# A change to a kernel

A Trainium2 kernel in raw Bass. Each change is traced through the code before it is run; then its result is given, and at the end why.

## The inputs

The reference program's inputs, by name, type and shape:

~~~text
L0_attn_u: float32 [2, 512, 256]
L0_attn_in_proj_kernel: float32 [256, 1288]
L0_attn_conv1d_weight: float32 [768, 4]
L0_attn_conv1d_bias: float32 [768]
L0_attn_dt_bias: float32 [8]
L0_attn_A_log: float32 [8]
L0_attn_D: float32 [8]
L0_attn_norm_weight: float32 [512]
L0_attn_out_proj_kernel: float32 [512, 256]
L0_ffn_in_gamma: float32 [256]
L0_ffn_in_beta: float32 [256]
L0_ffn_agg_w: float32 [256, 256]
L0_ffn_agg_b: float32 [256]
L0_ffn_pn_gamma: float32 [256]
L0_ffn_pn_beta: float32 [256]
L0_ffn_d1_w: float32 [256, 1024]
L0_ffn_d1_b: float32 [1024]
L0_ffn_d2_w: float32 [1024, 256]
L0_ffn_d2_b: float32 [256]
L0_ffn_bc_w: float32 [256, 256]
L0_ffn_bc_b: float32 [256]
L0_ffn_gate_w: float32 [256, 256]
L0_ffn_gate_b: float32 [256]
L0_ffn_out_gamma: float32 [256]
L0_ffn_out_beta: float32 [256]
~~~

## The kernel

This version passes the check below. Parts that the changes do not touch are left out, as marked.

~~~python
from contextlib import ExitStack
import concourse.bass as bass
from concourse import mybir
F32 = mybir.dt.float32
BF16 = mybir.dt.bfloat16
AX = mybir.AxisListType
ALU = mybir.AluOpType
ACT = mybir.ActivationFunctionType
P = 128
def macaron_program(nc: bass.Bass, a, out):
    NB, L, D = a["u"].shape
    KT = D // P
    NT = NB * L // P
    NC = L // P
    DI, CW = a["out_proj"].shape[0], a["conv_w"].shape[1]
    NH = a["D"].shape[0]
    HD = DI // NH
# ... lines 18 to 20 left out
    H = a["d1_w"].shape[1]
    HT = H // P
    STEPS = 4
    PAIRS = NT // 2
    LAST = [NC * (b + 1) - 1 for b in range(NB)]
    ORDER = LAST + [i for i in range(NT) if i not in LAST]
    EPS_LN, EPS_FFN = 1e-5, 1e-6
    with ExitStack() as ctx:
        def sb(name, shape, dt=F32):
            return ctx.enter_context(nc.sbuf_tensor(name, shape, dt))
        def sem(name):
            return ctx.enter_context(nc.semaphore(name))
# ... lines 33 to 36 left out
        bank = [x[:, :] for x in banks]
        x_sb = [sb(f"x{n}", [P, NT, D]) for n in range(3)]
        x_sb.append(x_sb[0])
        xn = sb("xn", [P, NT, D])
        xnT = sb("xnT", [P, KT, NT * P])
        ident = sb("ident", [P, P])
        ones = sb("ones", [P, P])
        avg = sb("avg", [P, P])
        tri = sb("tri", [P, P])
        after = sb("after", [P, P])
# ... lines 47 to 50 left out
        w_gate = sb("w_gate", [P, KT, D])
        w_agg = sb("w_agg", [P, KT, D])
        w_bc = sb("w_bc", [P, KT, D])
        w_d1 = sb("w_d1", [P, 3, KT, H], BF16)
        w_d2 = sb("w_d2", [P, 3, HT, D], BF16)
        conv_w = sb("conv_w", [P, CT, CW])
        row_gate_b = sb("row_gate_b", [1, D])
        gam = sb("gam", [P, D])
        bet = sb("bet", [P, D])
        head_par = sb("head_par", [P, 3, NH])
        ROWS = [("in_gamma", KT), ("in_beta", KT), ("agg_b", KT), ("pn_gamma", KT), ("pn_beta", KT),
                ("d2_b", KT), ("d1_b", HT), ("norm_w", XT), ("conv_b", CT), ("bc_b", KT)]
        row_at, n_rows = {}, 0
        for name, n in ROWS:
            row_at[name] = (n_rows, n)
            n_rows += n
        rows = sb("rows", [n_rows, P])
        cols = sb("cols", [P, n_rows])
        def col(name):
# ... lines 70 to 97 stand in the diff
        lastT = sb("lastT", [P, KT, NB])
        lastg = sb("lastg", [P, KT, NB])
        th = sb("th", [P, 2 * (STEPS + 1), KT, NB])
# ... lines 101 to 103 left out
        TC = NB + 2
# ... lines 105 to 107 left out
        hp = sb("hp", [P, HT, 3, NB], BF16)
        hrest = sb("hrest", [P, HT, NB])
# ... lines 110 to 124 left out
        hr = sb("hr", [P, HT, NB])
        hb = sb("hb", [P, HT, NB])
        hg = sb("hg", [P, HT, NB])
        c1 = sb("c1", [P, HT])
        cv = sb("cv", [P, 3, L])
        flat_cv = cv[:, :, :].rearrange("p t n -> p (t n)")
        uT = flat_cv[:, 0:2 * DI].rearrange("p (s t n) -> p s t n", s=2, n=P)
        usq = flat_cv[:, 2 * DI:3 * DI]
# ... lines 133 to 140 stand in the diff
        dte = sb("dte", [P, NT, NH])
        dtl = sb("dtl", [P, NT, NH])
        dt = sb("dt", [P, NT, NH])
# ... lines 144 to 151 left out
        R = sb("R", [P, 2, NH, P])
        E = sb("E", [P, 2, NH, P])
        M = E
# ... lines 155 to 161 left out
        S_first = x_sb[0][:, :, :].rearrange("p t n -> p (t n)").rearrange("p (s n) -> p s n", n=DI)
        yo = sb("yo", [P, 2, DI])
        Sd = yo
        yd = sb("yd", [P, 2, DI])
# ... lines 166 to 177 stand in the diff
        last_ps, last_mid, last_done, agg_ps, th_done, consts16 = map(
            sem, "last_ps last_mid last_done agg_ps th_done consts16".split())
        tg_done, t_hi, t_left, t_mid, t_lo, mean_ps, mu_done, dc_done, sq_done, var_ps, vs_done, rs_done = map(
            sem, "tg_done t_hi t_left t_mid t_lo mean_ps mu_done dc_done sq_done var_ps vs_done rs_done".split())
        gW_done, c1_done, mgW_done, h_ps, hs_done, hc_done, hr_done, hb_done, gelu_done, h_hi, h_left, h_mid, h_lo = map(
            sem, "gW_done c1_done mgW_done h_ps hs_done hc_done hr_done hb_done gelu_done h_hi h_left h_mid h_lo".split())
        d2_ps, thb_done, dsum_done, bcol_ps, bcol_done, b_hi, b_left, b_mid, b_lo, bdiag_done, bc_ps = map(
            sem, "d2_ps thb_done dsum_done bcol_ps bcol_done b_hi b_left b_mid b_lo bdiag_done bc_ps".split())
        ob_done, o_done, og_done, xb_done, x_done = map(sem, "ob_done o_done og_done xb_done x_done".split())
        dt_ps, dt_v, dt_n, dt_e, dt_l, dt_done, ea_done, dA_done, cs_ps, cs_done, rest_done, exps_done, wd_done = map(
            sem, "dt_ps dt_v dt_n dt_e dt_l dt_done ea_done dA_done cs_ps cs_done rest_done exps_done wd_done".split())
        proj_ps, tap0_done, conv_done, xc_done, z_ps, sz_done = map(
            sem, "proj_ps tap0_done conv_done xc_done z_ps sz_done".split())
        R_done, seg_ready, E_done, M_done, G_ps, GT_done, Bt_ps, Bt_done = map(
            sem, "R_done seg_ready E_done M_done G_ps GT_done Bt_ps Bt_done".split())
        xt_ps, xt_done, xdt_done, xw_done, xD_done, st_ps, Sd_done, S_done = map(
            sem, "xt_ps xt_done xdt_done xw_done xD_done st_ps Sd_done S_done".split())
        y_ps, yoff_ps, yo_done, yd_done, xo_done, u_done, ss_done, se_done, sr_done = map(
            sem, "y_ps yoff_ps yo_done yd_done xo_done u_done ss_done se_done sr_done".split())
        uT_ps, uT_done, out_ps, x2_done, stored = map(
            sem, "uT_ps uT_done out_ps x2_done stored".split())
# ... lines 199 to 201 left out
        def as_row(v):
            return v.rearrange("(o n) -> o n", o=1)
        def every_partition(v):
# ... lines 205 to 213 stand in the diff
        STATE_WITH = {CT + 2 + n: n for n in range(NC - 1)}
        Z_ORDER = ORDER
        def state(i):
            n = STATES.index(i)
            return S_first[:, n, :] if n < NT // 2 else S_more[:, n - NT // 2, :]
        def offs(p):
            return sum(i % NC > 0 for i in ORDER[:p])
        THOUGHT_AT = NB + 1
        STEP_AT = {THOUGHT_AT + 1 + s: s for s in range(STEPS)}
        @block.sync
# ... lines 224 to 234 stand in the diff
            sp.dma_start(w_out[:, :, :], a["out_proj"].rearrange("(t p) n -> p t n", p=P)).then_inc(ld_out, 16)
            for p, i in enumerate(ORDER):
                sp.wait_ge(x_done, NT + p + 1)
                sp.dma_start(out_tiles[:, i, :], x_sb[3][:, i, :]).then_inc(stored, 16)
            sp.wait_ge(stored, all_of(NT))
        @block.gpsimd
        def _(pool):
            for t, v in ((ident, 0.0), (ones, 1.0), (avg, 1.0 / D), (tri, 1.0), (after, 1.0), (mhalf, -0.5), (zero, 0.0)):
                pool.memset(t[:, :], v).then_inc(consts_zeroed, 1)
            pool.wait_ge(consts_zeroed, 7)
            pool.affine_select(out=ident[:, :], in_=ident[:, :], compare_op=ALU.not_equal, fill=1.0, base=0,
# ... lines 246 to 252 left out
            def ln_rstd(k):
                pool.wait_ge(ve_done, k + 1)
                n = slice(bn_before[k], bn_before[k + 1])
                inv_root(rstd[:, n], ve[:, n], len(LN_TILES[k])).then_inc(rstd_done, 1)
            def thought_rstd(n):
                pool.wait_ge(vs_done, n + 1)
                inv_root(rs[:, :], vs[:, :], NB).then_inc(rs_done, 1)
            def add_beta(x, part):
                pool.wait_ge(beta_ready, 1)
                pool.tensor_tensor(x[:, part, :], x[:, part, :],
                                   bet[:, :].unsqueeze(1).to_broadcast([P, part.stop - part.start, D]), ALU.add).then_inc(xb_done, 1)
            pool.wait_ge(consts_done, 3)
            pool.tensor_copy(identb[:, :], ident[:, :]).then_inc(consts16, 1)
            pool.tensor_copy(onesb[:, :], ones[:, :]).then_inc(consts16, 1)
# ... lines 267 to 281 stand in the diff
                pool.tensor_tensor(R[:, p % 2, :, :], dA[:, ORDER[p], :].unsqueeze(2).to_broadcast([P, NH, P]),
                                   tri[:, :].unsqueeze(1).to_broadcast([P, NH, P]), ALU.mult).then_inc(R_done, 1)
            def per_head(dst, src, w):
                return pool.tensor_tensor(dst.rearrange("p (h q) -> p h q", h=NH), src.rearrange("p (h q) -> p h q", h=NH),
                                          w.unsqueeze(2).to_broadcast([P, NH, HD]), ALU.mult)
            def x_dt(p):
                i = ORDER[p]
# ... lines 289 to 313 left out
            for p in range(NT):
# ... lines 315 to 318 left out
                if p in STEP_AT:
                    thought_rstd(STEPS + STEP_AT[p])
                if ORDER[p] % NC > 0:
                    pool.wait_ge(yo_done, offs(p) + 1)
                    pool.wait_ge(xD_done, p + 1)
                    pool.tensor_tensor(xD[:, p % 2, :], xD[:, p % 2, :], yo[:, p % 2, :], ALU.add).then_inc(xo_done, 1)
                if p + 1 < NT:
                    x_D(p + 1)
                if p >= 1:
                    ln_rstd(IN2[p - 1])
                    if p - 1 in LAST2:
                        ln_rstd(LAST2[p - 1])
# ... lines 331 to 347 stand in the diff
            act.dma_start(gam[:, :], every_partition(a["out_gamma"])).then_inc(ld_aff, 16)
            act.dma_start(bet[:, :], every_partition(a["out_beta"])).then_inc(ld_aff, 16)
# ... lines 350 to 386 stand in the diff
            act.activation(dte[:, :, :], dtn[:, :, :], ACT.Exp).then_inc(dt_e, 1)
            act.wait_ge(dt_e, 1)
            act.activation(dtl[:, :, :], dte[:, :, :], ACT.Ln, bias=ones[:, 0:1]).then_inc(dt_l, 1)
            act.wait_ge(ld_conv, 16)
            act.wait_ge(cols_ready, 1)
            def tap0(n):
# ... lines 393 to 396 left out
                act.activation(cv[:, n % 3, :], bank[(2, 3, 4)[n % 3]], ACT.Identity,
                               bias=col("conv_b")[:, ct:ct + 1], scale=conv_w[:, ct, CW - 1:CW]).then_inc(tap0_done, 1)
# ... lines 399 to 467 left out
                gate2(p)
        @block.tensor
        def _(pe):
# ... lines 471 to 498 stand in the diff
                for b in range(NB):
                    for t in range(KT):
                        last = pe.matmul(bank[5][:, t * NB + b:t * NB + b + 1], xnn[:, b, t * P:(t + 1) * P], ident[:, P - 1:P],
# ... lines 502 to 508 stand in the diff
                        last = pe.matmul(bank[5][:, 4 + m * NB:4 + (m + 1) * NB], w_agg[:, t, m * P:(m + 1) * P], lastg[:, t, :],
                                         start=(t == 0), stop=(t == KT - 1))
                last.then_inc(agg_ps, 1)
            def variance(n):
                pe.wait_ge(sq_done, n + 1)
                for t in range(KT):
                    last = pe.matmul(bank[5][:, 8:8 + NB], avg[:, :], sq[:, t, :], start=(t == 0), stop=(t == KT - 1))
                last.then_inc(var_ps, 1)
            def up(f, s):
                n, at = STEPS * f + s, (STEPS + 1) * f + s
                pe.wait_ge(th_done, at + 1)
                for t in range(KT):
                    last = pe.matmul(bank[5][:, 8:8 + NB], avg[:, :], th[:, at, t, :], start=(t == 0), stop=(t == KT - 1))
# ... lines 522 to 528 stand in the diff
                    if f == 0 and m == HT // 2:
                        variance(n)
                    for c in range(3):
                        for t in range(KT):
                            moving = tp[:, t, :, 0:(TC if n == 0 else NB)]
                            last = pe.matmul(bank[4][:, m * 3 * TC:m * 3 * TC + width], w_d1[:, c, t, m * P:(m + 1) * P], moving,
                                             start=(c == 0 and t == 0), stop=(c == 2 and t == KT - 1))
                last.then_inc(h_ps, 1)
            def down(f, s):
# ... lines 538 to 544 stand in the diff
                            last = pe.matmul(bank[5][:, 16 + m * 3 * NB:16 + (m + 1) * 3 * NB], w_d2[:, c, t, m * P:(m + 1) * P],
                                             hp[:, t, :, :].rearrange("p c b -> p (c b)"),
                                             start=(c == 0 and t == 0), stop=(c == 2 and t == HT - 1))
                last.then_inc(d2_ps, 1)
            def spread_columns(f):
                pe.wait_ge(ld_bc, 16)
                at = (STEPS + 1) * f + STEPS
                pe.wait_ge(th_done, at + 1)
                for m in range(KT):
                    for t in range(KT):
                        last = pe.matmul(bank[5][:, 4 + m * NB:4 + (m + 1) * NB], w_bc[:, t, m * P:(m + 1) * P], th[:, at, t, :],
                                         start=(t == 0), stop=(t == KT - 1))
                last.then_inc(bcol_ps, 1)
            def spread_rows(f):
                pe.wait_ge(bdiag_done, 3 * (f + 1))
                for b in range(NB):
                    for t in range(KT):
                        for c in range(3):
                            last = pe.matmul(bank[4][:, b * D + t * P:b * D + (t + 1) * P], onesb[:, :], bdiag[:, c, t * NB + b, :],
                                             start=(c == 0), stop=(c == 2))
                last.then_inc(bc_ps, 1)
            thought_in(0)
            thought_agg(0)
# ... lines 568 to 584 stand in the diff
            for i in range(NT):
                for t in range(KT):
                    last = pe.matmul(bank[5][:, i * NH:(i + 1) * NH], xnT[:, t, i * P:(i + 1) * P], w_in[:, t, base:base + NH],
                                     start=(t == 0), stop=(t == KT - 1))
            last.then_inc(dt_ps, 1)
# ... lines 590 to 596 stand in the diff
                for t in range(KT):
                    last = pe.matmul(bank[(2, 3, 4)[n % 3]], w_in[:, t, DI + ct * P:DI + (ct + 1) * P], xnT[:, t, b * L:(b + 1) * L],
                                     start=(t == 0), stop=(t == KT - 1))
                last.then_inc(proj_ps, 1)
            def gate_z(n):
# ... lines 602 to 604 left out
                for t in range(KT):
                    last = pe.matmul(bank[6], xnT[:, t, i * P:(i + 1) * P], w_in[:, t, 0:DI],
                                     start=(t == 0), stop=(t == KT - 1))
                last.then_inc(z_ps, 1)
# ... lines 609 to 613 left out
            def turn_x(i):
# ... lines 615 to 617 left out
                for t in range(XT):
                    last = pe.transpose(bank[i % 2][:, t * P:(t + 1) * P], xc[:, t, i * P:(i + 1) * P], ident[:, :])
# ... lines 620 to 649 left out
            def segments(p):
# ... lines 651 to 653 left out
                for j in range(2):
                    last = pe.matmul(bank[2 + j], after[:, :], R[:, p % 2, :, :].rearrange("p h l -> p (h l)")[:, j * 512:(j + 1) * 512],
# ... lines 656 to 677 left out
            def within_chunk(p):
# ... lines 679 to 684 left out
                for h in range(NH):
                    last = pe.matmul(bank[6][:, h * HD:(h + 1) * HD], M[:, p % 2, h, :], xdt[:, p % 2, h * HD:(h + 1) * HD],
                                     start=True, stop=True)
                last.then_inc(y_ps, 1)
            def turn_u(p):
# ... lines 690 to 694 left out
                for t in range(XT):
                    last = pe.transpose(bank[0][:, t * P:(t + 1) * P], yd[:, p % 2, t * P:(t + 1) * P], ident[:, :])
                last.then_inc(uT_ps, 1)
            def project_out(p):
# ... lines 699 to 702 left out
                else:
                    pe.wait_ge(sg2_done, p - 1)
                for t in range(XT):
                    last = pe.matmul(bank[1][:, 0:D], uT[:, p % 2, t, :], w_out[:, t, :],
                                     start=(t == 0), stop=(t == XT - 1))
# ... lines 708 to 714 stand in the diff
                last.then_inc(xnT2_ps, 1)
            def gate2(p):
                tok = slice(ORDER[p] * P, (ORDER[p] + 1) * P)
# ... lines 718 to 720 left out
                else:
                    pe.wait_ge(sg2_done, p)
                for t in range(KT):
                    pe.matmul(bank[1][:, 0:D], xnT[:, t, tok], w_gate[:, t, :], start=(t == 0), stop=False)
                pe.matmul(bank[1][:, 0:D], ones[0:1, :], row_gate_b[:, :], start=False, stop=True).then_inc(gate2_ps, 1)
# ... lines 726 to 760 left out
        def _(dve):
            def ln_stats(k, src, wait):
                tiles = LN_TILES[k]
                at = bn_before[k]
                for n, i in enumerate(tiles):
                    wait(i)
                    dve.bn_stats(bn[:, at + n, :], src(n, i)).then_inc(bn_done, 1)
                for n, i in enumerate(tiles):
                    dve.wait_ge(bn_done, at + n + 1)
                    dve.bn_aggr(mv[:, at + n, :], bn[:, at + n, :]).then_inc(ag_done, 1)
                dve.wait_ge(ag_done, bn_before[k + 1])
                dve.tensor_scalar(ve[:, at:bn_before[k + 1]], mv[:, at:bn_before[k + 1], 1], LN_EPS[k], None, ALU.add).then_inc(ve_done, 1)
# ... lines 773 to 790 stand in the diff
                dve.wait_ge(cols_ready, 1)
                at, _ = row_at["pn_gamma"]
                both = cols[:, at:at + 2 * KT].rearrange("p (c t) -> p t c", c=2)
                dve.tensor_copy(tp[:, :, 0, NB:TC], both).then_inc(gb_parts, 1)
                dve.wait_ge(gb_parts, 1)
                dve.tensor_tensor(gb_rest[:, :, :], both, tp[:, :, 0, NB:TC], ALU.subtract).then_inc(gb_parts, 1)
# ... lines 797 to 799 left out
                dve.tensor_tensor(tp[:, :, 2, NB:TC], gb_rest[:, :, :], tp[:, :, 1, NB:TC], ALU.subtract).then_inc(gb_parts, 2)
# ... lines 801 to 806 left out
            def thought_first(f):
                dve.wait_ge(agg_ps, f + 1)
                at = (STEPS + 1) * f
                dve.tensor_tensor(th[:, at, :, :], bank[5][:, 4:4 + KT * NB].rearrange("p (t b) -> p t b", t=KT), wide(col("agg_b")),
                                  ALU.add).then_inc(th_done, 1)
            def step_parts(f, s):
                n, at = STEPS * f + s, (STEPS + 1) * f + s
# ... lines 814 to 826 left out
            def step_mean(f, s):
                n, at = STEPS * f + s, (STEPS + 1) * f + s
# ... lines 829 to 878 left out
            def step_end(f, s):
                n, at = STEPS * f + s, (STEPS + 1) * f + s
# ... lines 881 to 886 left out
            def vector_parts(f):
# ... lines 888 to 895 left out
                dve.tensor_tensor(brest[:, :, :], bcol[:, :, :], bp[:, 0, :, :], ALU.subtract).then_inc(b_left, 1)
# ... lines 897 to 899 left out
                dve.tensor_tensor(bp[:, 2, :, :], brest[:, :, :], bp[:, 1, :, :], ALU.subtract).then_inc(b_lo, 1)
            def vector_diagonals(f):
                dve.wait_ge(b_lo, f + 1)
                dve.wait_ge(consts16, 2)
                for c in range(3):
# ... lines 905 to 912 stand in the diff
            def out_centred(k):
# ... lines 914 to 979 stand in the diff
            dve.tensor_tensor(dtv[:, :, :], bank[5][:, 0:N64].rearrange("p (t h) -> p t h", t=NT), by_tile(head_par[:, 0, :]),
                              ALU.add).then_inc(dt_v, 1)
            dve.wait_ge(dt_v, 1)
            flat = lambda v: v[:, :, :].rearrange("p t h -> p (t h)")
            dve.scalar_tensor_tensor(out=flat(dtn), in0=flat(dtv), scalar=-1.0, in1=flat(dtv), op0=ALU.mult, op1=ALU.min).then_inc(dt_n, 1)
            dve.wait_ge(dt_l, 1)
            dve.scalar_tensor_tensor(out=flat(dt), in0=flat(dtv), scalar=0.0, in1=flat(dtl), op0=ALU.max, op1=ALU.add).then_inc(dt_done, 1)
            dve.wait_ge(dt_done, 1)
            dve.wait_ge(ea_done, 1)
            dve.scalar_tensor_tensor(out=dA[:, :, :], in0=dt[:, :, :], scalar=-1.0, in1=by_tile(ea[:, :]), op0=ALU.mult,
                                     op1=ALU.mult).then_inc(dA_done, 1)
            heads = lambda v: v.rearrange("p (h q) -> p h q", h=NH)
            def convolve(n):
                b, ct = divmod(n, CT)
                dve.wait_ge(tap0_done, n + 1)
                for k in range(1, CW):
                    dst = cv[:, n % 3, k:L]
# ... lines 997 to 1040 left out
            def masked(p):
# ... lines 1042 to 1044 left out
                dve.tensor_tensor(GT[:, p % 2, :], bank[1][:, 0:P], tri[:, :], ALU.mult).then_inc(GT_done, 1)
            def weights(p):
                dve.wait_ge(E_done, p + 1)
                dve.wait_ge(GT_done, p + 1)
                dve.tensor_tensor(M[:, p % 2, :, :], E[:, p % 2, :, :], GT[:, p % 2, :].unsqueeze(1).to_broadcast([P, NH, P]), ALU.mult)\
                   .then_inc(M_done, 1)
            def residual(p):
                i = ORDER[p]
                dve.wait_ge(out_ps, p + 1)
                dve.wait_ge(sr_done, p + 1)
                dve.scalar_tensor_tensor(out=x_sb[2][:, i, :], in0=bank[1][:, 0:D], scalar=sr[:, i:i + 1],
                                         in1=x_sb[1][:, i, :], op0=ALU.mult, op1=ALU.add).then_inc(x2_done, 1)
# ... lines 1057 to 1070 stand in the diff
                    dve.tensor_tensor(o[:, i, :], o[:, i, :], xn[:, i, :], ALU.add).then_inc(o_done, 1)
            masked(0)
            weights(0)
            for p in range(NT):
                i, j = ORDER[p], p % 2
# ... lines 1076 to 1131 left out
            ln_stats(OUT2, tiles_of(o), lambda i: dve.wait_ge(o_done, PAIRS + ORDER.index(i) + 1))
            out_centred(OUT2)
            gated_2(range(NT // 2, NT))
# ... lines 1135 to 1141 stand in the diff
    "out_proj": "L0_attn_out_proj_kernel", "in_gamma": "L0_ffn_in_gamma", "in_beta": "L0_ffn_in_beta", "agg_w": "L0_ffn_agg_w",
    "agg_b": "L0_ffn_agg_b", "pn_gamma": "L0_ffn_pn_gamma", "pn_beta": "L0_ffn_pn_beta", "d1_w": "L0_ffn_d1_w",
    "d1_b": "L0_ffn_d1_b", "d2_w": "L0_ffn_d2_w", "d2_b": "L0_ffn_d2_b", "bc_w": "L0_ffn_bc_w", "bc_b": "L0_ffn_bc_b",
# ... lines 1145 to 1162 left out
~~~

## The check

Each version is built for the chip and then run in the instruction-level simulator with its race detector on. The run must end, and the outputs must be finite and agree with the reference within bounds. A version can fail by a data race, a semaphore race, a deadlock, NaN or inf, wrong values, a read of memory that it has not written, or a refusal by the build. The simulator fills memory that was never written with NaN and refuses most reads of bytes that still belong to an earlier tile.

## Change 1, to the kernel above

~~~diff
--- before.py
+++ after.py
@@ -70,28 +70,29 @@
             at, n = row_at[name]
             return cols[:, at:at + n]
         OTHERS = [i for i in range(NT) if i not in LAST]
-        HALF = [list(range(NT // 2)), list(range(NT // 2, NT))]
-        LN = [("in", 0, LAST, EPS_LN), ("last", 0, LAST, EPS_FFN), ("in", 1, OTHERS, EPS_LN),
-              ("out", 0, HALF[0], EPS_FFN), ("out", 0, HALF[1], EPS_FFN),
-              ("mamba", 0, HALF[0], EPS_LN),
-              ("mamba", 1, HALF[1], EPS_LN)]
+        PAIR = [[2 * g, 2 * g + 1] for g in range(PAIRS)]
+        LN = [("in", LAST, EPS_LN), ("last", LAST, EPS_FFN), ("in", OTHERS, EPS_LN)]
+        OUT1, MAMBA = {}, {}
+        for kind, g in (("out", 0), ("out", 1), ("mamba", 0), ("out", 2), ("mamba", 1), ("out", 3), ("mamba", 2), ("mamba", 3)):
+            (OUT1 if kind == "out" else MAMBA)[g] = len(LN)
+            LN.append((kind, PAIR[g], EPS_FFN if kind == "out" else EPS_LN))
         IN2, LAST2 = {}, {}
         for p, i in enumerate(ORDER):
             IN2[p] = len(LN)
-            LN.append(("in", 1, [i], EPS_LN))
+            LN.append(("in", [i], EPS_LN))
             if i in LAST:
                 LAST2[p] = len(LN)
-                LN.append(("last", 1, [i], EPS_FFN))
+                LN.append(("last", [i], EPS_FFN))
         OUT2 = len(LN)
-        LN += [("out", 1, ORDER[:NT // 2], EPS_FFN), ("out", 1, ORDER[NT // 2:], EPS_FFN)]
-        LN_TILES = [g[2] for g in LN]
-        LN_EPS = [g[3] for g in LN]
-        MAMBA_LN = 5
+        LN += [("out", ORDER[:NT // 2], EPS_FFN), ("out", ORDER[NT // 2:], EPS_FFN)]
+        LN_TILES = [g[1] for g in LN]
+        LN_EPS = [g[2] for g in LN]
         bn_before = [sum(len(t) for t in LN_TILES[:k]) for k in range(len(LN_TILES) + 1)]
         bn = sb("bn", [P, bn_before[-1], 6])
         mv = sb("mv", [P, bn_before[-1], 2])
         ve = sb("ve", [P, bn_before[-1]])
         rstd = sb("rstd", [P, bn_before[-1]])
+        nb = sb("nb", [P, NT])
         xnn = sb("xnn", [P, NB, D])
         sz = sb("sz", [P, NT, DI])
         sg, o = sz[:, :, 0:D], sz[:, :, D:2 * D]
@@ -133,8 +134,11 @@
         bdiag = sb("bdiag", [P, 3, KT * NB, P], BF16)
         xc = sb("xc", [P, CT, NB * L])
         flat_xc = xc[:, :, :].rearrange("p t n -> p (t n)")
-        raw = [flat_xc[:, 0:KT * H], flat_xc[:, KT * H:2 * KT * H]]
-        left = flat_xc[:, 2 * KT * H:3 * KT * H]
+        raw = [flat_xc[:, q * KT * H // 2:(q + 1) * KT * H // 2] for q in range(4)]
+        def part(q, c):
+            w = (w_d1, w_d2)[q // 2][:, c, :, :].rearrange("p t n -> p (t n)")
+            n = KT * H // 2
+            return w[:, q % 2 * n:(q % 2 + 1) * n]
         N64 = NT * NH
         dtv = sb("dtv", [P, NT, NH])
         dtn = sb("dtn", [P, NT, NH])
@@ -166,12 +170,13 @@
         ss = sb("ss", [P, NT])
         se = sb("se", [P, NT])
         sr = sb("sr", [P, NT])
-        ld_x, ld_x2, ld_rows, ld_chain, ld_d1, ld_d2, ld_gate, ld_bc, ld_aff, ld_head, ld_in, ld_conv, ld_out = map(
-            sem, "ld_x ld_x2 ld_rows ld_chain ld_d1 ld_d2 ld_gate ld_bc ld_aff ld_head ld_in ld_conv ld_out".split())
+        ld_x, ld_x2, ld_rows, ld_agg, ld_gate, ld_bc, ld_aff, ld_head, ld_in, ld_conv, ld_out = map(
+            sem, "ld_x ld_x2 ld_rows ld_agg ld_gate ld_bc ld_aff ld_head ld_in ld_conv ld_out".split())
+        ld_d = [sem(n) for n in ("ld_d1_first", "ld_d1_second", "ld_d2_first", "ld_d2_second")]
         consts_zeroed, consts_done, rows_T, cols_ready, gamma_ready, beta_ready, out_scaled = map(
             sem, "consts_zeroed consts_done rows_T cols_ready gamma_ready beta_ready out_scaled".split())
-        bn_done, ag_done, ve_done, rstd_done, xn_done, xnn_done = map(
-            sem, "bn_done ag_done ve_done rstd_done xn_done xnn_done".split())
+        bn_done, ag_done, ve_done, rstd_done, nb_done, xn_last, xn_others, xn_mamba, xn2_done, xnn_done = map(
+            sem, "bn_done ag_done ve_done rstd_done nb_done xn_last xn_others xn_mamba xn2_done xnn_done".split())
         xnT_ps, xnT_done, gate_ps, sg_done = map(sem, "xnT_ps xnT_done gate_ps sg_done".split())
         xnT2_ps, xnT2_done, gate2_ps, sg2_done = map(sem, "xnT2_ps xnT2_done gate2_ps sg2_done".split())
         w_hi, w_left, w_mid, w_lo, gb_parts, gb_left = map(sem, "w_hi w_left w_mid w_lo gb_parts gb_left".split())
@@ -205,9 +210,6 @@
             return as_row(v).to_broadcast([P, v.shape[0]])
         def all_of(n):
             return 16 * n
-        XN_ORDER = LAST + OTHERS, list(range(NT)), ORDER
-        def xn_ready(r, i):
-            return NT * r + XN_ORDER[r].index(i) + 1
         STATES = [i for i in range(NT) if i % NC < NC - 1]
         Z_WITH = {1 + n: n for n in range(NT - 2)}
         TURN_WITH = {CT + 1 + i: i for i in range(NC)}
@@ -224,11 +226,17 @@
         def _(sp):
             for i in LAST:
                 sp.dma_start(x_sb[0][:, i, :], x_tiles[:, i, :]).then_inc(ld_x, 16)
-            sp.dma_start(raw[0].rearrange("p (t n) -> p t n", t=KT), a["d1_w"].rearrange("(t p) n -> p t n", p=P)).then_inc(ld_d1, 16)
-            sp.dma_start(w_agg[:, :, :], a["agg_w"].rearrange("(t p) n -> p t n", p=P)).then_inc(ld_chain, 16)
-            sp.dma_start(raw[1].rearrange("p (t n) -> p t n", t=HT), a["d2_w"].rearrange("(t p) n -> p t n", p=P)).then_inc(ld_d2, 16)
+            for name, n in ROWS[0::2]:
+                at, _ = row_at[name]
+                sp.dma_start(rows[at:at + n, :], a[name].rearrange("(t p) -> t p", p=P)).then_inc(ld_rows, 16)
+            sp.dma_start(w_agg[:, :, :], a["agg_w"].rearrange("(t p) n -> p t n", p=P)).then_inc(ld_agg, 16)
+            for t in range(KT):
+                sp.dma_start(raw[t], a["d1_w"][t * P:(t + 1) * P, :]).then_inc(ld_d[t], 16)
             for b in range(NB):
                 sp.dma_start(x_sb[0][:, NC * b:LAST[b], :], x_tiles[:, NC * b:LAST[b], :]).then_inc(ld_x2, 16)
+            for h in range(2):
+                rows_of = a["d2_w"][h * H // 2:(h + 1) * H // 2, :]
+                sp.dma_start(raw[2 + h].rearrange("p (t n) -> p t n", n=D), rows_of.rearrange("(t p) n -> p t n", p=P)).then_inc(ld_d[2 + h], 16)
             sp.dma_start(w_gate[:, :, :], a["gate_w"].rearrange("(t p) n -> p t n", p=P)).then_inc(ld_gate, 16)
             sp.dma_start(w_bc[:, :, :], a["bc_w"].rearrange("(t p) n -> p t n", p=P)).then_inc(ld_bc, 16)
             sp.dma_start(w_in[:, :, :], a["in_proj"].rearrange("(t p) n -> p t n", p=P)).then_inc(ld_in, 16)
@@ -267,15 +275,33 @@
             ln_rstd(0)
             ln_rstd(1)
             for s in range(STEPS):
+                thought_rstd(s)
+                if s == 0:
+                    ln_rstd(2)
+                    at = bn_before[2]
+                    for n, i in enumerate(OTHERS):
+                        pool.tensor_scalar(xn[:, i, :], x_sb[0][:, i, :], mv[:, at + n, 0:1], rstd[:, at + n:at + n + 1],
+                                           ALU.subtract, ALU.mult).then_inc(xn_others, 1)
                 if s == 1:
-                    ln_rstd(2)
-                thought_rstd(s)
-                if s == 2:
-                    pool.wait_ge(xn_done, NT)
-                    for h in HALF:
-                        add_beta(x_sb[0], slice(h[0], h[-1] + 1))
-            for k in range(3, MAMBA_LN + 2):
-                ln_rstd(k)
+                    pool.wait_ge(xn_others, len(OTHERS))
+                    for g in range(PAIRS):
+                        add_beta(x_sb[0], slice(2 * g, 2 * g + 2))
+            def add_xn(g):
+                pair = slice(2 * g, 2 * g + 2)
+                pool.wait_ge(ob_done, 2 * g + 2)
+                pool.tensor_tensor(o[:, pair, :], o[:, pair, :], xn[:, pair, :], ALU.add).then_inc(o_done, 1)
+            add_xn(0)
+            add_xn(1)
+            ln_rstd(OUT1[0])
+            add_xn(2)
+            ln_rstd(OUT1[1])
+            ln_rstd(MAMBA[0])
+            add_xn(3)
+            ln_rstd(OUT1[2])
+            ln_rstd(MAMBA[1])
+            ln_rstd(OUT1[3])
+            ln_rstd(MAMBA[2])
+            ln_rstd(MAMBA[3])
             def seg_moving(p):
                 if p >= 2:
                     pool.wait_ge(seg_ready, p - 1)
@@ -331,17 +357,17 @@
                 pool.wait_ge(se_done, p + 1)
                 inv_root(sr[:, ORDER[p]:ORDER[p] + 1], se[:, ORDER[p]:ORDER[p] + 1], 1).then_inc(sr_done, 1)
                 if p >= 4:
-                    pool.wait_ge(xn_done, 2 * NT + p - 3)
+                    pool.wait_ge(xn2_done, p - 3)
                     add_beta(x_sb[2], slice(ORDER[p - 4], ORDER[p - 4] + 1))
             ln_rstd(IN2[NT - 1])
             for p in range(NT - 4, NT):
-                pool.wait_ge(xn_done, 2 * NT + p + 1)
+                pool.wait_ge(xn2_done, p + 1)
                 add_beta(x_sb[2], slice(ORDER[p], ORDER[p] + 1))
             ln_rstd(OUT2)
             ln_rstd(OUT2 + 1)
         @block.scalar
         def _(act):
-            for name, n in ROWS:
+            for name, n in ROWS[1::2]:
                 at, _ = row_at[name]
                 act.dma_start(rows[at:at + n, :], a[name].rearrange("(t p) -> t p", p=P)).then_inc(ld_rows, 16)
             act.dma_start(row_gate_b[:, :], as_row(a["gate_b"])).then_inc(ld_gate, 16)
@@ -350,37 +376,45 @@
             for n, name in enumerate(("dt_bias", "A_log", "D")):
                 act.dma_start(head_par[:, n, :], every_partition(a[name])).then_inc(ld_head, 16)
             act.dma_start(conv_w[:, :, :], a["conv_w"].rearrange("(t p) k -> p t k", p=P)).then_inc(ld_conv, 16)
-            def turn(r, pairs):
-                for g in pairs:
-                    n = PAIRS * r + g
-                    act.wait_ge(xnT_ps, n + 1)
-                    act.activation(xnT[:, :, 2 * P * g:2 * P * (g + 1)], bank[n % 2].rearrange("p (t n) -> p t n", t=KT),
-                                   ACT.Copy).then_inc(xnT_done, 1)
-            def gate(f, g):
-                act.wait_ge(gate_ps, PAIRS * f + g + 1)
-                act.activation(sg[:, 2 * g:2 * g + 2, :], bank[(2, 3, 6, 7)[g]].rearrange("p (t n) -> p t n", t=2),
-                               ACT.Tanh, scale=0.5).then_inc(sg_done, 1)
-            def split(n, ld, parts):
-                act.wait_ge(ld, 16)
-                act.activation(parts(0), raw[n], ACT.Copy).then_inc(w_hi, 1)
-                act.wait_ge(w_left, n + 1)
-                act.activation(parts(1), left, ACT.Copy).then_inc(w_mid, 1)
+            def turn(r, g):
+                n = PAIRS * r + g
+                act.wait_ge(xnT_ps, n + 1)
+                act.activation(xnT[:, :, 2 * P * g:2 * P * (g + 1)], bank[n % 2].rearrange("p (t n) -> p t n", t=KT),
+                               ACT.Copy).then_inc(xnT_done, 1)
+            def gate(i):
+                act.wait_ge(gate_ps, i + 1)
+                act.activation(sg[:, i, :], bank[(2, 3, 6, 7)[i % 4]][:, 0:D], ACT.Tanh, scale=0.5).then_inc(sg_done, 1)
             def gelu(n):
                 act.wait_ge(hb_done, n + 1)
                 act.activation(hg[:, :, :], hb[:, :, :], ACT.Gelu).then_inc(gelu_done, 1)
-            split(0, ld_d1, lambda c: w_d1[:, c, :, :].rearrange("p t n -> p (t n)"))
-            split(1, ld_d2, lambda c: w_d2[:, c, :, :].rearrange("p t n -> p (t n)"))
+            for n in range(2):
+                for q in (2 * n, 2 * n + 1):
+                    act.wait_ge(ld_d[q], 16)
+                    act.activation(part(q, 0), raw[q], ACT.Copy).then_inc(w_hi, 1)
+                for q in (2 * n, 2 * n + 1):
+                    act.wait_ge(w_left, q + 1)
+                    act.activation(part(q, 1), raw[q], ACT.Copy).then_inc(w_mid, 1)
             for s in range(STEPS):
                 gelu(s)
                 if s == 1:
-                    turn(0, range(PAIRS))
-                if s == 2:
-                    gate(0, 0)
-                if s == 3:
-                    gate(0, 1)
-                    gate(0, 2)
-            gate(0, 3)
-            turn(1, range(PAIRS))
+                    for g in range(PAIRS):
+                        turn(0, g)
+                if s >= 2:
+                    gate(s - 2)
+            for i in range(2, NT):
+                gate(i)
+            def normalise_pair(g):
+                at = bn_before[MAMBA[g]]
+                act.wait_ge(o_done, g + 1)
+                for n, i in enumerate(PAIR[g]):
+                    act.wait_ge(nb_done, g + 1)
+                    act.activation(xn[:, i, :], x_sb[1][:, i, :], ACT.Identity, bias=nb[:, i:i + 1], scale=rstd[:, at + n:at + n + 1])\
+                       .then_inc(xn_mamba, 1)
+            normalise_pair(0)
+            for g in range(1, PAIRS):
+                normalise_pair(g)
+                turn(1, g - 1)
+            turn(1, PAIRS - 1)
             act.wait_ge(ld_head, all_of(3))
             act.activation(ea[:, :], head_par[:, 1, :], ACT.Exp).then_inc(ea_done, 1)
             act.wait_ge(dt_n, 1)
@@ -471,28 +505,30 @@
             pe.wait_ge(consts_done, 3)
             pe.wait_ge(ld_rows, all_of(len(ROWS)))
             pe.transpose(bank[5][:, 0:n_rows], rows[:, :], ident[0:n_rows, 0:n_rows]).then_inc(rows_T, 1)
-            def turn(r, pairs):
-                for g in pairs:
-                    n = PAIRS * r + g
-                    if n >= 2:
-                        pe.wait_ge(xnT_done, n - 1)
-                    for i in (2 * g, 2 * g + 1):
-                        pe.wait_ge(xn_done, xn_ready(r, i))
-                        for t in range(KT):
-                            last = pe.transpose(bank[n % 2][:, t * 2 * P + (i % 2) * P:t * 2 * P + (i % 2 + 1) * P],
-                                                xn[:, i, t * P:(t + 1) * P], ident[:, :])
-                    last.then_inc(xnT_ps, 1)
-            def gates(f, g):
-                if g == 0:
+            def turn(r, g):
+                n = PAIRS * r + g
+                if n >= 2:
+                    pe.wait_ge(xnT_done, n - 1)
+                if r == 1:
+                    pe.wait_ge(xn_mamba, 2 * g + 2)
+                else:
+                    pe.wait_ge(xn_last, NB)
+                    pe.wait_ge(xn_others, len(OTHERS))
+                for i in PAIR[g]:
+                    for t in range(KT):
+                        last = pe.transpose(bank[n % 2][:, t * 2 * P + (i % 2) * P:t * 2 * P + (i % 2 + 1) * P],
+                                            xn[:, i, t * P:(t + 1) * P], ident[:, :])
+                last.then_inc(xnT_ps, 1)
+            def gate(i):
+                if i == 0:
                     pe.wait_ge(ld_gate, all_of(2))
-                pe.wait_ge(xnT_done, PAIRS * 2 * f + g + 1)
-                dst = bank[(2, 3, 6, 7)[g]]
-                for i in (2 * g, 2 * g + 1):
-                    half = dst[:, (i % 2) * D:(i % 2 + 1) * D]
-                    for t in range(KT):
-                        pe.matmul(half, xnT[:, t, i * P:(i + 1) * P], w_gate[:, t, :], start=(t == 0), stop=False)
-                    last = pe.matmul(half, ones[0:1, :], row_gate_b[:, :], start=False, stop=True)
-                last.then_inc(gate_ps, 1)
+                if i >= 4:
+                    pe.wait_ge(sg_done, i - 3)
+                pe.wait_ge(xnT_done, i // 2 + 1)
+                dst = bank[(2, 3, 6, 7)[i % 4]][:, 0:D]
+                for t in range(KT):
+                    pe.matmul(dst, xnT[:, t, i * P:(i + 1) * P], w_gate[:, t, :], start=(t == 0), stop=False)
+                pe.matmul(dst, ones[0:1, :], row_gate_b[:, :], start=False, stop=True).then_inc(gate_ps, 1)
             def thought_in(f):
                 pe.wait_ge(xnn_done, NB * (f + 1))
                 pe.wait_ge(cols_ready, 1)
@@ -502,7 +538,7 @@
                                          start=True, stop=True)
                 last.then_inc(last_ps, 1)
             def thought_agg(f):
-                pe.wait_ge(ld_chain, 16)
+                pe.wait_ge(ld_agg, 16)
                 pe.wait_ge(last_done, f + 1)
                 for m in range(KT):
                     for t in range(KT):
@@ -522,7 +558,7 @@
                 last.then_inc(mean_ps, 1)
                 pe.wait_ge(t_lo, n + 1)
                 if n == 0:
-                    pe.wait_ge(w_lo, 1)
+                    pe.wait_ge(w_lo, 2)
                     pe.wait_ge(gb_parts, 5)
                 width = 3 * TC if n == 0 else 3 * NB
                 for m in range(HT):
@@ -538,7 +574,7 @@
                 n = STEPS * f + s
                 pe.wait_ge(h_lo, n + 1)
                 if n == 0:
-                    pe.wait_ge(w_lo, 2)
+                    pe.wait_ge(w_lo, 4)
                 for m in range(KT):
                     for c in range(3):
                         for t in range(HT):
@@ -568,17 +604,22 @@
             for s in range(STEPS):
                 up(0, s)
                 if s == 1:
-                    turn(0, range(0, 2))
-                elif s >= 2:
-                    gates(0, 2 * s - 4)
+                    turn(0, 0)
+                    turn(0, 1)
+                if s >= 2:
+                    gate(s - 2)
                 down(0, s)
                 if s == 1:
-                    turn(0, range(2, PAIRS))
-                elif s >= 2:
-                    gates(0, 2 * s - 3)
+                    turn(0, 2)
+                    turn(0, 3)
             spread_columns(0)
+            gate(2)
+            gate(3)
             spread_rows(0)
-            turn(1, range(PAIRS))
+            for i in range(4, NT):
+                gate(i)
+            for g in range(PAIRS):
+                turn(1, g)
             pe.wait_ge(ld_in, 16)
             pe.wait_ge(xnT_done, 2 * PAIRS)
             base = DI + CD
@@ -590,7 +631,7 @@
             def project(n):
                 b, ct = divmod(n, CT)
                 if n < 3:
-                    pe.wait_ge(sg_done, PAIRS)
+                    pe.wait_ge(sg_done, NT)
                     pe.wait_ge(ob_done, NT)
                 else:
                     pe.wait_ge(conv_done, (CW - 1) * (n - 2))
@@ -708,7 +749,7 @@
                 last.then_inc(out_ps, 1)
             def turn_xn2(p):
                 i = ORDER[p]
-                pe.wait_ge(xn_done, 2 * NT + p + 1)
+                pe.wait_ge(xn2_done, p + 1)
                 pe.wait_ge(uT_done, min(p + 2, NT))
                 for t in range(KT):
                     last = pe.transpose(bank[0][:, t * P:(t + 1) * P], xn[:, i, t * P:(t + 1) * P], ident[:, :])
@@ -773,18 +814,17 @@
             def normalise(k, n, src, dst):
                 at = bn_before[k] + n
                 return dve.tensor_scalar(dst, src, mv[:, at, 0:1], rstd[:, at:at + 1], ALU.subtract, ALU.mult)
-            def normalise_group(k, src, dst):
+            def normalise_group(k, x, done):
                 dve.wait_ge(rstd_done, k + 1)
                 for n, i in enumerate(LN_TILES[k]):
-                    normalise(k, n, src[:, i, :], dst[:, i, :]).then_inc(xn_done, 1)
+                    normalise(k, n, x[:, i, :], xn[:, i, :]).then_inc(done, 1)
             wide = lambda v: v.unsqueeze(2).to_broadcast([P, v.shape[1], NB])
-            def left_over(n, parts):
-                dve.wait_ge(w_hi, n + 1)
-                if n > 0:
-                    dve.wait_ge(w_lo, n)
-                dve.tensor_tensor(left, raw[n], parts(0), ALU.subtract).then_inc(w_left, 1)
-                dve.wait_ge(w_mid, n + 1)
-                dve.tensor_tensor(parts(2), left, parts(1), ALU.subtract).then_inc(w_lo, 1)
+            def without_high(q):
+                dve.wait_ge(w_hi, q + 1)
+                dve.tensor_tensor(raw[q], raw[q], part(q, 0), ALU.subtract).then_inc(w_left, 1)
+            def low(q):
+                dve.wait_ge(w_mid, q + 1)
+                dve.tensor_tensor(part(q, 2), raw[q], part(q, 1), ALU.subtract).then_inc(w_lo, 1)
             def columns():
                 dve.wait_ge(rows_T, 1)
                 dve.tensor_copy(cols[:, :], bank[5][:, 0:n_rows]).then_inc(cols_ready, 1)
@@ -905,8 +945,7 @@
                     dve.tensor_tensor(bdiag[:, c, :, :], identb[:, :].unsqueeze(1).to_broadcast([P, KT * NB, P]),
                                       bp[:, c, :, :].rearrange("p t b -> p (t b)").unsqueeze(2).to_broadcast([P, KT * NB, P]),
                                       ALU.mult).then_inc(bdiag_done, 1)
-            def gated(f, i, read):
-                read()
+            def gated(i):
                 b = i // NC
                 dve.scalar_tensor_tensor(out=o[:, i, :], in0=sg[:, i, :], scalar=1.0, in1=bank[4][:, b * D:(b + 1) * D],
                                          op0=ALU.add, op1=ALU.mult).then_inc(ob_done, 1)
@@ -914,66 +953,87 @@
                 for n, i in enumerate(LN_TILES[k]):
                     dve.scalar_tensor_tensor(out=o[:, i, :], in0=o[:, i, :], scalar=mv[:, bn_before[k] + n, 0:1], in1=gam[:, :],
                                              op0=ALU.subtract, op1=ALU.mult).then_inc(og_done, 1)
-            def out_added(f, h, k):
+            def out_added(f, before, k):
                 dve.wait_ge(rstd_done, k + 1)
                 for n, i in enumerate(LN_TILES[k]):
-                    dve.wait_ge(og_done, NT * f + h * NT // 2 + n + 1)
-                    dve.wait_ge(xb_done, h + 1 if f == 0 else 2 + h * NT // 2 + n + 1)
+                    dve.wait_ge(og_done, NT * f + before + n + 1)
+                    dve.wait_ge(xb_done, before // 2 + 1 if f == 0 else PAIRS + before + n + 1)
                     at = bn_before[k] + n
                     dve.scalar_tensor_tensor(out=x_sb[2 * f + 1][:, i, :], in0=o[:, i, :], scalar=rstd[:, at:at + 1],
                                              in1=x_sb[2 * f][:, i, :], op0=ALU.mult, op1=ALU.add).then_inc(x_done, 1)
             tiles_of = lambda t: lambda n, i: t[:, i, :]
-            parts_1 = lambda c: w_d1[:, c, :, :].rearrange("p t n -> p (t n)")
-            parts_2 = lambda c: w_d2[:, c, :, :].rearrange("p t n -> p (t n)")
             x = x_sb[0]
             ln_stats(0, tiles_of(x), lambda i: dve.wait_ge(ld_x, all_of(NB)))
-            normalise_group(0, x, xn)
-            ln_stats(1, tiles_of(xn), lambda i: dve.wait_ge(xn_done, xn_ready(0, i)))
+            normalise_group(0, x, xn_last)
+            ln_stats(1, tiles_of(xn), lambda i: dve.wait_ge(xn_last, LAST.index(i) + 1))
             dve.wait_ge(rstd_done, 2)
             for b in range(NB):
                 normalise(1, b, xn[:, LAST[b], :], xnn[:, b, :]).then_inc(xnn_done, 1)
             columns()
-            left_over(0, parts_1)
+            without_high(0)
+            without_high(1)
             thought_start(0)
+            low(0)
+            low(1)
             thought_first(0)
             for s in range(STEPS):
                 step_parts(0, s)
                 step_mean(0, s)
+                if s == 0:
+                    without_high(2)
                 step_variance(s)
                 if s == 0:
-                    left_over(1, parts_2)
-                    ln_stats(2, tiles_of(x), lambda i: dve.wait_ge(ld_x2, all_of(NB)))
+                    without_high(3)
                 if s == 1:
-                    normalise_group(2, x, xn)
-                if s == 2:
                     dve.wait_ge(ld_aff, all_of(2))
                     dve.tensor_scalar(bet[:, :], bet[:, :], 0.5, None, ALU.mult).then_inc(beta_ready, 1)
                     dve.tensor_scalar(gam[:, :], gam[:, :], 0.5, None, ALU.mult).then_inc(gamma_ready, 1)
                 step_hidden(s)
+                if s == 0:
+                    low(2)
                 step_gelu(s)
+                if s == 0:
+                    low(3)
+                    ln_stats(2, tiles_of(x), lambda i: dve.wait_ge(ld_x2, all_of(NB)))
                 step_end(0, s)
             vector_parts(0)
             vector_diagonals(0)
             dve.wait_ge(bc_ps, 1)
-            for i in range(NT):
-                gated(0, i, lambda: dve.wait_ge(sg_done, i // 2 + 1))
-            for g in range(PAIRS):
-                pair = slice(2 * g, 2 * g + 2)
-                dve.wait_ge(ob_done, 2 * g + 2)
-                dve.tensor_tensor(o[:, pair, :], o[:, pair, :], xn[:, pair, :], ALU.add).then_inc(o_done, 1)
-            for h in range(2):
-                ln_stats(3 + h, tiles_of(o), lambda i: dve.wait_ge(o_done, i // 2 + 1))
+            def gated_pair(g):
+                for i in PAIR[g]:
+                    dve.wait_ge(sg_done, i + 1)
+                    gated(i)
+            def out_stats(g):
+                ln_stats(OUT1[g], tiles_of(o), lambda i: dve.wait_ge(o_done, g + 1))
+            def out_pair(g):
+                out_added(0, 2 * g, OUT1[g])
+                ln_stats(MAMBA[g], tiles_of(x_sb[1]), lambda i: dve.wait_ge(x_done, i + 1))
+            def mamba_bias(g):
+                at = bn_before[MAMBA[g]]
+                dve.wait_ge(rstd_done, MAMBA[g] + 1)
+                dve.scalar_tensor_tensor(out=nb[:, 2 * g:2 * g + 2], in0=mv[:, at:at + 2, 0], scalar=-1.0, in1=rstd[:, at:at + 2],
+                                         op0=ALU.mult, op1=ALU.mult).then_inc(nb_done, 1)
             dve.wait_ge(gamma_ready, 1)
-            for h in range(2):
-                out_centred(3 + h)
-            for h in range(2):
-                out_added(0, h, 3 + h)
-            for h in range(2):
-                ln_stats(MAMBA_LN + h, tiles_of(x_sb[1]), lambda i: dve.wait_ge(x_done, i + 1))
-                if h == 0:
-                    dve.wait_ge(xnT_ps, PAIRS)
-            for h in range(2):
-                normalise_group(MAMBA_LN + h, x_sb[1], xn)
+            gated_pair(0)
+            gated_pair(1)
+            out_stats(0)
+            gated_pair(2)
+            out_centred(OUT1[0])
+            out_stats(1)
+            out_pair(0)
+            gated_pair(3)
+            out_centred(OUT1[1])
+            out_stats(2)
+            out_pair(1)
+            mamba_bias(0)
+            out_centred(OUT1[2])
+            out_stats(3)
+            out_pair(2)
+            mamba_bias(1)
+            out_centred(OUT1[3])
+            out_pair(3)
+            mamba_bias(2)
+            mamba_bias(3)
             by_tile = lambda v: v.unsqueeze(1).to_broadcast([P, NT, NH])
             dve.wait_ge(ld_head, all_of(3))
             dve.wait_ge(dt_ps, 1)
@@ -1057,14 +1117,15 @@
                 ln_stats(IN2[p], tiles_of(x_sb[2]), lambda i: dve.wait_ge(x2_done, p + 1))
             def next_xn(p):
                 i = ORDER[p]
-                normalise_group(IN2[p], x_sb[2], xn)
+                normalise_group(IN2[p], x_sb[2], xn2_done)
                 if p in LAST2:
-                    ln_stats(LAST2[p], tiles_of(xn), lambda i: dve.wait_ge(xn_done, 2 * NT + p + 1))
+                    ln_stats(LAST2[p], tiles_of(xn), lambda i: dve.wait_ge(xn2_done, p + 1))
                     dve.wait_ge(rstd_done, LAST2[p] + 1)
                     normalise(LAST2[p], 0, xn[:, i, :], xnn[:, p, :]).then_inc(xnn_done, 1)
             def gated_2(ps):
                 for p in ps:
-                    gated(1, ORDER[p], lambda: dve.wait_ge(sg2_done, p + 1))
+                    dve.wait_ge(sg2_done, p + 1)
+                    gated(ORDER[p])
                 for p in ps:
                     i = ORDER[p]
                     dve.wait_ge(ob_done, NT + p + 1)
@@ -1135,7 +1196,7 @@
             out_added(1, 0, OUT2)
             ln_stats(OUT2 + 1, tiles_of(o), lambda i: dve.wait_ge(o_done, PAIRS + ORDER.index(i) + 1))
             out_centred(OUT2 + 1)
-            out_added(1, 1, OUT2 + 1)
+            out_added(1, NT // 2, OUT2 + 1)
 _SHORT = {
     "u": "L0_attn_u", "in_proj": "L0_attn_in_proj_kernel", "conv_w": "L0_attn_conv1d_weight", "conv_b": "L0_attn_conv1d_bias",
     "dt_bias": "L0_attn_dt_bias", "A_log": "L0_attn_A_log", "D": "L0_attn_D", "norm_w": "L0_attn_norm_weight",
~~~

### Trace

1. Diff in order.
- LN table: groups become 0 in/LAST, 1 last, 2 in/OTHERS, 3 out0, 4 out1, 5 mamba0, 6 out2, 7 mamba1, 8 out3, 9 mamba2, 10 mamba3, then the second round. New `nb` is [P, NT].
- `raw` becomes four pieces of `xc`; `part(q, c)` slices `w_d1` or `w_d2`; `left` goes.
- Semaphores: `ld_d[0..3]`, `ld_agg`, and `xn_last`, `xn_others`, `xn_mamba`, `xn2_done`, `nb_done` in place of `xn_done`.
- sync and scalar queues: the rows are divided between them, and d1 and d2 are loaded in halves.
- gpsimd: normalises OTHERS, adds `xn` into `o`, and takes a new rstd order.
- scalar: quarter splits, gates per tile, mamba normalisation with `nb`.
- tensor: gates per tile on banks 2, 3, 6, 7, per-pair turns, new `w_lo` counts.
- vector: `without_high`/`low`, pairwise output, `mamba_bias`.

2. Weight halves. KT = D // P = 2, and `for t in range(KT)` runs over `raw[t]` and `ld_d[t]`. A piece holds KT*H/2 = H columns, which is what `a["d1_w"][t*P:(t+1)*P, :]` delivers. A half of d2 has H/2 rows, so HT/2 tiles of D, and H*D/(2P) = H. Shapes agree. For q = 0: scalar reads raw[0] and raises `w_hi` to 1; vector waits 1, rewrites raw[0], raises `w_left` to 1; scalar waits 1, writes part 1, raises `w_mid`; vector `low(0)` waits 1. For q = 3 the counts are 4 throughout. The in-place rewrite of raw is therefore ordered after scalar's read by `w_hi`, and the later read by `w_mid`.

3. Can those waits lock? Scalar reaches gelu(0) only after `w_left` is 4. Vector issues `without_high(3)` after `step_variance(0)` and before `step_hidden(0)`, so it needs no gelu. PE's first `up` wants `w_lo` 2, given by `low(0)` and `low(1)` before the loop. `down(0, 0)` wants 4; `low(3)` precedes `step_end(0, 0)`. No cycle appears.

4. Row loads on two queues share `ld_rows`. The only printed wait is `all_of(len(ROWS))`, the total, so a mixture of completions cannot satisfy it early.

5. rstd order. gpsimd runs k = 0, 1, 2, 3, 4, (5 after 3 and 4), 6, 7, 8, 9, 10. Vector's stats come as out_stats(0)=3, out_stats(1)=4, out_pair(0)→5, out_stats(2)=6, out_pair(1)→7, out_stats(3)=8, out_pair(2)→9, out_pair(3)→10. Both rise by one, so `ve_done`, `bn_done`, `ag_done` and `rstd_done` match their thresholds.

6. Progress of the pairwise section.
- out_stats(0) needs `o_done` 1, from add_xn(0) after `ob_done` 2.
- gpsimd then waits ln_rstd(3), met by out_stats(0). add_xn(2) wants `ob_done` 6, met by gated_pair(2), which precedes out_pair(0).
- add_xn(3) sits behind ln_rstd(5), which needs mamba stats from out_pair(0); that needs `rstd_done` 4, already given. gated_pair(3) follows.
- out_stats(3) needs `o_done` 4, then out_pair(3) needs `rstd_done` 9, and mamba_bias(3) needs 11. All are reachable.

7. `xb_done`: four adds in round one, so thresholds before//2+1 = 1, 2, 3, 4. In round two, PAIRS + before + n + 1 gives 5 first and 12 last, matching eight single-tile adds.

8. Gates. gate(4) writes bank 2 after `sg_done` 1, meaning scalar has read gate(0); gate(7) waits 4. `gate_ps` and `sg_done` count one per tile, and `project` waits NT.

9. `xn` overwritten by scalar. normalise_pair(g) waits `o_done` g+1, so gpsimd's read of that pair is over. PE's first-round transposes ended at `xnT_ps` 4, which scalar waited for in turn(0, 3). `nb_done` g+1 carries rstd, mv and x_sb[1] across from vector. The second PE round waits `xn_mamba` 2g+2. This region holds.

10. The new gpsimd normalisation at s = 0 is:
`ln_rstd(2)` and then `pool.tensor_scalar(xn[:, i, :], x_sb[0][:, i, :], mv[:, at + n, 0:1], rstd[:, at + n:at + n + 1], ...)`.
Who orders the operands? `mv` and `x_sb[0]`: ln_rstd waits `ve_done` 3, which vector raises after waiting for `ag_done`, itself after the loads. Those are closed. `rstd`: bn_before[2] is 4 (two tiles in each of groups 0 and 1), so inv_root writes rstd columns 4 to 9 and raises `rstd_done` to 3 on completion. The first tensor_scalar reads column 4 as a per-partition scalar, and the second column 5. Between the write and these reads there is no `pool.wait_ge(rstd_done, 3)`. `ln_rstd` is printed whole: it waits on `ve_done`, issues inv_root and returns.

11. Does queue order close it? The language's rules say same-engine waits are often required because pipelines are deep. The Trainium skill's GPSIMD page says completion of an instruction gates what waits on its semaphore and does not hold back the next Pool instruction. Its named stale case is a read across cores; here both instructions use the same partitions, so that measured case is not this one. The page gives no completion guarantee for a pointer scalar read straight after its producer either. The Vector page measures exactly that pattern as stale on VectorE, which is not proof for gpsimd.

12. The code's own treatment of this engine helps. gpsimd raises `consts_zeroed` and waits for 7 before `affine_select` rewrites the same tile. Before adding `yo` into `xD` it waits `xD_done`, whose producer `x_D` is called on gpsimd itself. The new code waits `xn_others` for 6 before `add_beta` overwrites tiles that gpsimd just read. Each is a same-engine, same-partition dependency with a semaphore; the rstd read is the sole one printed without. In the version before, vector did this job behind `dve.wait_ge(rstd_done, k + 1)` in normalise_group, and that wait was not carried over.

13. Remaining gpsimd accesses: add_xn reads `xn` of OTHERS after the `xn_others` wait, and LAST tiles from vector behind `ob_done`. add_beta over LAST tiles is after vector's reads, since vector later raised `ve_done` 3. The operands are SBUF only, legal for gpsimd.

14. Weighing. Counts, thresholds and progress hold, so deadlock and semaphore faults are unlikely. The one unordered pair is inv_root's write of rstd[4:10] against the tensor_scalar reads, present on every schedule because nothing stands between them. It comes early, in step 0. The forecast is that the race detector will report a data race on `rstd`; the doubt is whether it takes gpsimd's in-order queue as sufficient for one engine.

Verdict before the run: it fails with a data race (chance of passing: 17 in 100).

### Result

The version failed with a data race.

~~~text
RaceCondition: Single-core race (core 0)
READ(rstd) without proper synchronization with prior op WRITE(rstd) which is Pool instruction #21, but this READ is only synchronized with Pool instructions through #20.
Prior Instruction I-112 :  PL TensorTensor wait:S[ve_done]>=3 out=[dt.float32@rstd_set+4:[[44, 128], [1, 6]]] in=[dt.float32@ve_set+4:[[44, 128], [1, 6]], dt.float32@mhalf_set:[[1, 128], [0, 6]]] op=AluOpType.pow  update:S[rstd_done]++1
Current Instruction I-113 :  PL TensorScalarPtr out=[dt.float32@xn_set:[[2048, 128], [1, 256]]] in=[dt.float32@x0_set:[[2048, 128], [1, 256]], dt.float32@mv_set+8:[[88, 128], [1, 1]], dt.float32@rstd_set+4:[[44, 128], [1, 1]]] op0=AluOpType.subtract reverse0=False op1=AluOpType.mult reverse1=False apply_transpose=False is_tensor_scalar_addr=False is_scalar_tensor_tensor=False is_tensor_tensor_scan=False negate_second_output=False  update:S[xn_others]++1
~~~

## Trying a fix

Step 10 found this fault. Prior I-112, Pool #21, writes `rstd` columns 4 to 9 and raises `rstd_done`. I-113 reads column 4, synchronised only through #20. A repair needs Pool to wait for `rstd_done` 3 before the loop; one wait covers all six columns.

~~~diff
--- before.py
+++ after.py
@@ -279,4 +279,5 @@
                 if s == 0:
                     ln_rstd(2)
+                    pool.wait_ge(rstd_done, 3)
                     at = bn_before[2]
                     for n, i in enumerate(OTHERS):
~~~

Pool raises `rstd_done` once in each of `ln_rstd(0)`, `ln_rstd(1)` and `ln_rstd(2)`, so a wait for 3 includes the write of columns 4 to 9. All three increments are issued before the wait, and it needs nothing further from another engine, so it adds no deadlock. `add_beta` already waits for `xn_others`. The remaining risk is a second fault hidden behind this early stop, in the new pairwise section or a left-out line; the printed counts there recount correctly. Chance of passing: 87 in 100.

The patched version passed the check.

The pass confirms that the wait closes the reported pair and that no second fault lay behind it in the simulator; the patched version was not run on a chip. It cures the fault, since the wait orders the very columns that the loop reads. The wait could equally stand after `at = bn_before[2]`.

## Why change 1 failed

The rule that decides the case fits the message: a Pool read of bytes that an earlier Pool instruction wrote needs a wait that covers that write, directly or through another engine that waited for it, or an explicit drain of Pool between the two, and queue order does not count.

Before change 1 the Vector engine normalised these tiles behind `dve.wait_ge(rstd_done, k + 1)`.

Harm on a chip is unclear: both operands list 128 partitions, so each core reads what it wrote itself, and the Trainium skill's GPSIMD page measures staleness across cores.

The trace in hindsight. Step 10 decided it, and it holds: the message confirms its offset, width and pair.

Step 14's doubt, whether the detector "takes gpsimd's in-order queue as sufficient", is settled: it does not. Step 11's question about the chip stays open.

Step 10's use of `inv_root`, and step 12's claim that `x_D` produces `xD_done`, rest on left-out bodies; the message bears out the first. The patched version's pass agrees with the counts of steps 2 to 9 under the simulator.

To carry over. When a consumer moves onto the engine that produces its operand, check that the wait it had on its old engine moves too: this checker demands, between a Pool write and a later Pool read of the same bytes, a semaphore wait that covers the write or an explicit drain.
